# A change to a kernel

A Trainium2 kernel in Tile for eight cores. Each change is traced through the code before it is run; then its result is given, and at the end why.

## The inputs

From the reference program:

~~~python
kernel_name = 'mk_conv_seq_d2_conv_nchw512_64207e'
def setup_float32(seed: int = 0):
    np.random.seed(seed)
    _w = jnp.asarray
    def _rec_inputs():
        import jax
        import jax.numpy as jnp
        _gk = jax.random.key(0)
        x = -0.0002928 + 1 * jax.random.normal(jax.random.fold_in(_gk, 1), (8, 512, 32, 32), jnp.float32)
        return x
    x = _rec_inputs()
    def _L0_conv_setup():
        import jax, jax.numpy as jnp
        import numpy as np
        GROUPS = 8
        N_HEADS = 8
        EPS = 1e-05
        key = jax.random.key(0)
        ks = jax.random.split(key, 3)
        B, C, H, W = (8, 512, 32, 32)
        x = jax.random.normal(ks[0], (B, C, H, W), dtype=jnp.float32)
        qkv_w = jax.random.normal(ks[1], (3 * C, C), dtype=jnp.float32) * (1.0 / np.sqrt(C))
        proj_w = jax.random.normal(ks[2], (C, C), dtype=jnp.float32) * (1.0 / np.sqrt(C))
        return {'x': x, 'norm_gamma': jnp.ones((C,), jnp.float32), 'norm_beta': jnp.zeros((C,), jnp.float32), 'qkv_w': qkv_w, 'qkv_b': jnp.zeros((3 * C,), jnp.float32), 'proj_w': proj_w, 'proj_b': jnp.zeros((C,), jnp.float32)}
    _L0_conv_all = _L0_conv_setup()
    _L0_conv_in = {k: v for k, v in _L0_conv_all.items() if k in ('norm_gamma', 'norm_beta', 'qkv_w', 'qkv_b', 'proj_w', 'proj_b', )}
    del _L0_conv_all
    def _L1_conv_setup():
        import jax, jax.numpy as jnp
        import numpy as np
        EPS = 1e-05
        GROUPS = 8
        NUM_HEADS = 8
        def _group_norm(x, w, b):
            B, C, H, W = x.shape
            xg = x.reshape(B, GROUPS, -1)
            mean = xg.mean(axis=-1, keepdims=True)
            var = xg.var(axis=-1, keepdims=True)
            xn = ((xg - mean) * jax.lax.rsqrt(var + EPS)).reshape(B, C, H, W)
            return xn * w[None, :, None, None] + b[None, :, None, None]
        key = jax.random.key(0)
        ks = jax.random.split(key, 6)
        C = 512
        s = 1.0 / np.sqrt(C)
        return {'x': jax.random.normal(ks[0], (8, C, 32, 32), dtype=jnp.float32), 'gn_w': jnp.ones((C,), jnp.float32), 'gn_b': jnp.zeros((C,), jnp.float32), 'wq': jax.random.normal(ks[1], (C, C), jnp.float32) * s, 'bq': jnp.zeros((C,), jnp.float32), 'wk': jax.random.normal(ks[2], (C, C), jnp.float32) * s, 'bk': jnp.zeros((C,), jnp.float32), 'wv': jax.random.normal(ks[3], (C, C), jnp.float32) * s, 'bv': jnp.zeros((C,), jnp.float32), 'wp': jax.random.normal(ks[4], (C, C), jnp.float32) * s, 'bp': jnp.zeros((C,), jnp.float32)}
    _L1_conv_all = _L1_conv_setup()
    _L1_conv_in = {k: v for k, v in _L1_conv_all.items() if k in ('gn_w', 'gn_b', 'wq', 'bq', 'wk', 'bk', 'wv', 'bv', 'wp', 'bp', )}
    del _L1_conv_all
    return {
        "x": x,
        "L0_conv_norm_gamma": _L0_conv_in["norm_gamma"],
        "L0_conv_norm_beta": _L0_conv_in["norm_beta"],
        "L0_conv_qkv_w": _L0_conv_in["qkv_w"],
        "L0_conv_qkv_b": _L0_conv_in["qkv_b"],
        "L0_conv_proj_w": _L0_conv_in["proj_w"],
        "L0_conv_proj_b": _L0_conv_in["proj_b"],
        "L1_conv_gn_w": _L1_conv_in["gn_w"],
        "L1_conv_gn_b": _L1_conv_in["gn_b"],
        "L1_conv_wq": _L1_conv_in["wq"],
        "L1_conv_bq": _L1_conv_in["bq"],
        "L1_conv_wk": _L1_conv_in["wk"],
        "L1_conv_bk": _L1_conv_in["bk"],
        "L1_conv_wv": _L1_conv_in["wv"],
        "L1_conv_bv": _L1_conv_in["bv"],
        "L1_conv_wp": _L1_conv_in["wp"],
        "L1_conv_bp": _L1_conv_in["bp"],
    }
def setup_inputs():
    return {k: jnp.asarray(v).astype(jnp.bfloat16) for k, v in setup_float32(0).items()}
~~~

## The kernel

This version passes the check below.

~~~python
from contextlib import ExitStack
import concourse.bass as bass
from concourse import mybir
from concourse.masks import make_identity
from concourse.libnrt import PhysicalAddress, get_dma_mask_from_physical, logical_to_physical_core_id
BF = mybir.dt.bfloat16
F32 = mybir.dt.float32
I32 = mybir.dt.int32
ACT = mybir.ActivationFunctionType
ALU = mybir.AluOpType
AX = mybir.AxisListType
ET = mybir.EngineType
P = 128
C = 512
S = 1024
KT = 4
NP = 4
HD = 64
EPS = 1e-5
SCALE = 0.125
LAG = 6
EBUFS = 14
def input_shard_spec():
    return {"x": (("core_a", "core_b", "hbm"), None, None, None)}
def kernel(tc, ins, outs):
    nc = tc.nc
    out = outs[0].rearrange("b c h w -> b c (h w)")
    x_dram = ins["x"].rearrange("b c h w -> (b c) (h w)")
    with ExitStack() as ctx:
        const = ctx.enter_context(tc.sbuf_pool(name="const", bufs=1))
        big = ctx.enter_context(tc.sbuf_pool(name="big", bufs=1))
        act = ctx.enter_context(tc.sbuf_pool(name="act", bufs=1))
        epool = ctx.enter_context(tc.sbuf_pool(name="epool", bufs=14))
        small = ctx.enter_context(tc.sbuf_pool(name="small", bufs=2))
        ps_s = ctx.enter_context(tc.psum_pool(name="ps_s", bufs=2))
        ps_o = ctx.enter_context(tc.psum_pool(name="ps_o", bufs=2))
        ps_m = ctx.enter_context(tc.psum_pool(name="ps_m", bufs=2))
        ctx.enter_context(tc.manual_schedule(engines={ET.PE}))
        x_sb = big.tile([P, KT, S], BF, name="x_sb")
        for kt in range(KT):
            eng = nc.scalar if kt % 2 else nc.sync
            eng.dma_start(out=x_sb[:, kt, :], in_=x_dram[kt * P:(kt + 1) * P, :])
        ident = const.tile([P, P], BF, name="ident")
        make_identity(nc, ident[:])
        half = const.tile([P, KT], F32, name="half")
        nc.gpsimd.memset(half[:], -0.5)
        names = ((("L0_conv_norm_gamma", 4), ("L0_conv_norm_beta", 4), ("L0_conv_qkv_b", 8), ("L0_conv_proj_b", 4)),
                 (("L1_conv_gn_w", 4), ("L1_conv_gn_b", 4), ("L1_conv_bq", 4), ("L1_conv_bk", 4), ("L1_conv_bp", 4)))
        rows, vb = [], []
        for i, bias in enumerate((ins["L0_conv_qkv_b"][2 * C:3 * C], ins["L1_conv_bv"])):
            rw = const.tile([20, P], BF, name=f"rows{i}")
            off = 0
            for name, n in names[i]:
                nc.gpsimd.dma_start(out=rw[off:off + n, :], in_=ins[name][0:n * P].rearrange("(k p) -> k p", p=P))
                off += n
            rows.append(rw)
            t = const.tile([P, C], BF, name=f"vb{i}")
            nc.gpsimd.dma_start(out=t[:], in_=bias.rearrange("(o c) -> o c", o=1).to_broadcast((P, C)))
            vb.append(t)
        wq = [big.tile([P, KT, C], BF, name=f"wq{i}") for i in range(2)]
        wk = [big.tile([P, KT, C], BF, name=f"wk{i}") for i in range(2)]
        wv = [big.tile([P, KT, C], BF, name=f"wv{i}") for i in range(2)]
        wp = [big.tile([P, KT, C], BF, name=f"wp{i}") for i in range(2)]
        W0 = ins["L0_conv_qkv_w"]
        def tload(dst, src):
            nc.sync.dma_start_transpose(out=dst, in_=src[:, :] if not isinstance(src, bass.AP) else src)
        tload(wq[0][:, :, 0:P], W0[0:P, :])
        tload(wk[0][:, :, 0:P], W0[C:C + P, :])
        tload(wv[0][:], W0[2 * C:3 * C, :])
        tload(wq[0][:, :, P:C], W0[P:C, :])
        tload(wk[0][:, :, P:C], W0[C + P:2 * C, :])
        tload(wp[0][:], ins["L0_conv_proj_w"])
        tload(wq[1][:], ins["L1_conv_wq"])
        tload(wk[1][:], ins["L1_conv_wk"])
        tload(wv[1][:], ins["L1_conv_wv"])
        tload(wp[1][:], ins["L1_conv_wp"])
        gmat = const.tile([P, 3, P], F32, name="gmat")
        nc.vector.memset(gmat[:], 0.0)
        for i, wgt in enumerate((1.0 / 64, 0.75 / 64, 1.0 / 65536)):
            for g in range(2):
                nc.vector.memset(gmat[g * 64:g * 64 + 64, i, g * 64:g * 64 + 64], wgt)
        vecs = const.tile([P, 40], F32, name="vecs")
        def load_vecs(i):
            tp = ps_m.tile([P, 512], BF, name="m")
            nc.tensor.transpose(tp[:, 0:20], rows[i][:], ident[0:20, 0:20])
            nc.vector.tensor_copy(vecs[:, i * 20:i * 20 + 20], tp[:, 0:20])
        def keep_warm(n):
            ps = ps_s.tile([P, 2, 512], F32, name="s")
            for i in range(n):
                nc.tensor.matmul(ps[:, i % 2, :], x_sb[:, 0, 0:P], x_sb[:, 0, 0:512], start=True, stop=True, skip_group_check=True)
        gam, bet = [vecs[:, 0:4], vecs[:, 20:24]], [vecs[:, 4:8], vecs[:, 24:28]]
        qb, kb = [vecs[:, 8:12], vecs[:, 28:32]], [vecs[:, 12:16], vecs[:, 32:36]]
        pb = [vecs[:, 16:20], vecs[:, 36:40]]
        recv = big.tile([P, 7, KT, S], BF, name="recv")
        flat = x_sb[:].rearrange("p k s -> p (k s)")
        rflat = recv[:].rearrange("p r k s -> p (r k s)")
        chunks = [(0, 512), (512, 256), (768, 256)]
        ych = {s0: flat[:, KT * s0:KT * (s0 + sl)].rearrange("p (k s) -> p k s", k=KT) for s0, sl in chunks}
        rch = {s0: rflat[:, 7 * KT * s0:7 * KT * (s0 + sl)].rearrange("p (r k s) -> p r k s", r=7, k=KT) for s0, sl in chunks}
        x1 = act.tile([P, KT, S], F32, name="x1")
        recs = const.tile([P, 2, 160], F32, name="recs")
        def finish_norm(li, gp):
            def t(name):
                return small.tile([P, KT], F32, name=name)
            mu, e2, nv, u, ms, y, sc, ym, sh = (t(n) for n in ("mu", "e2", "nv", "u", "ms", "y", "sc", "ym", "sh"))
            nc.vector.tensor_copy(mu[:], gp[:, :, 0])
            nc.vector.tensor_scalar_add(e2[:], gp[:, :, 1], EPS)
            nc.vector.tensor_mul(nv[:], mu[:], mu[:])
            nc.vector.tensor_sub(nv[:], nv[:], e2[:])
            nc.vector.tensor_scalar(u[:], nv[:], -1.0, EPS, ALU.mult, ALU.max)
            nc.gpsimd.tensor_tensor(y[:], u[:], half[:], ALU.pow)
            nc.vector.tensor_mul(ms[:], mu[:], gam[li])
            nc.vector.tensor_mul(sc[:], y[:], gam[li])
            nc.vector.tensor_mul(ym[:], y[:], ms[:])
            nc.vector.tensor_sub(sh[:], bet[li], ym[:])
            return sc, sh
        def apply_norm(xin, sc, sh):
            xn = act.tile([P, KT, S], BF, name="xn")
            for c in range(2):
                cs = slice(c * 512, c * 512 + 512)
                for kt in range(KT):
                    if kt == 3:
                        nc.scalar.activation(xn[:, kt, cs], xin[:, kt, cs], ACT.Identity, bias=sh[:, kt:kt + 1], scale=sc[:, kt:kt + 1])
                    else:
                        nc.vector.tensor_scalar(xn[:, kt, cs], xin[:, kt, cs], sc[:, kt:kt + 1], sh[:, kt:kt + 1], ALU.mult, ALU.add)
            return xn
        def second_moment(st, mv):
            nc.vector.scalar_tensor_tensor(st[:, 1:2], mv[:, 0:1], mv[:, 0:1], mv[:, 1:2], ALU.mult, ALU.add)
        def norm0():
            st = small.tile([P, KT, 2], F32, name="st0")
            bn = small.tile([P, 5, 6], F32, name="bn0")
            acc = small.tile([P, 2, 2], F32, name="acc")
            junk = epool.tile([P, 2, 512], BF, name="e")
            jk = junk[:].rearrange("p a b -> p (a b)")
            def on_dve(kt, pieces, slot):
                for i in range(pieces):
                    nc.vector.bn_stats(bn[:, slot + i, :], x_sb[:, kt, i * 512:i * 512 + 512])
                nc.vector.bn_aggr(st[:, kt, :], bn[:, slot:slot + pieces, :])
                second_moment(st[:, kt, :], st[:, kt, :])
            def on_act(kt, c0, n, i):
                nc.scalar.activation(jk[:, 0:n], x_sb[:, kt, c0:c0 + n], ACT.Identity, accum_out=acc[:, i, 0:1])
                nc.scalar.activation(jk[:, 0:n], x_sb[:, kt, c0:c0 + n], ACT.Square, accum_out=acc[:, i, 1:2])
            on_dve(0, 2, 0)
            on_dve(2, 2, 2)
            on_act(1, 0, S, 0)
            on_dve(3, 1, 4)
            nc.vector.tensor_scalar_mul(st[:, 3, :], st[:, 3, :], 0.5)
            on_act(3, 512, 512, 1)
            nc.vector.tensor_scalar_mul(st[:, 1, :], acc[:, 0, :], 1.0 / S)
            nc.vector.scalar_tensor_tensor(st[:, 3, :], acc[:, 1, :], 1.0 / S, st[:, 3, :], ALU.mult, ALU.add)
            keep_warm(11)
            load_vecs(0)
            gp = ps_m.tile([P, 512], F32, name="m")
            nc.tensor.matmul(gp[:, 0:8], gmat[:, 0, :], st[:].rearrange("p a b -> p (a b)"), start=True, stop=True)
            sc, sh = finish_norm(0, gp[:, 0:8].rearrange("p (k s) -> p k s", k=KT))
            keep_warm(4)
            load_vecs(1)
            keep_warm(4)
            return apply_norm(x_sb, sc, sh)
        bn1 = const.tile([P, KT, 3, 6], F32, name="bn1")
        sum1 = const.tile([P, KT, 2], F32, name="sum1")
        sq1 = const.tile([P, 256], BF, name="sq1")
        def norm1():
            st = small.tile([P, KT, 2], F32, name="st1")
            for kt in range(KT):
                nc.vector.bn_aggr(st[:, kt, :], bn1[:, kt, :, :])
                second_moment(st[:, kt, :], st[:, kt, :])
            gp = ps_m.tile([P, 512], F32, name="m")
            nc.tensor.matmul(gp[:, 0:8], gmat[:, 1, :], st[:].rearrange("p a b -> p (a b)"), start=True, stop=False)
            nc.tensor.matmul(gp[:, 0:8], gmat[:, 2, :], sum1[:].rearrange("p a b -> p (a b)"), start=False, stop=True)
            sc, sh = finish_norm(1, gp[:, 0:8].rearrange("p (k s) -> p k s", k=KT))
            keep_warm(10)
            return apply_norm(x1, sc, sh)
        def layer(li, xn, proj_out, units, chunks):
            q_sb = [act.tile([P, S], BF, name=f"q{p}") for p in range(NP)]
            k_sb = [act.tile([P, S], BF, name=f"k{p}") for p in range(NP)]
            v_sb = act.tile([P, 8, 8, 65], BF, name="v_sb")
            nc.gpsimd.memset(v_sb[:, :, :, 64:65], 1.0)
            o_sb = act.tile([P, 8, C], BF, name="o_sb")
            ot_sb = act.tile([P, KT, S], BF, name="ot_sb")
            groups = []
            clk = {"pe": 0.0, "act": 0.0, "dve": 0.0, "mode": 128}
            misc = [0.0, 0.0]
            ready = {}
            def dve(t, dur):
                clk["dve"] = max(clk["dve"], t) + dur
                return clk["dve"]
            def pe(t, dur, mode=128):
                clk["pe"] = max(clk["pe"], t) + dur + (109 if clk["mode"] != mode else 0)
                clk["mode"] = mode
                return clk["pe"]
            def add(key, mm, evac, t, cols, dur, n=KT):
                groups.append({"key": key, "mm": mm, "evac": evac, "t": t, "cols": cols, "dur": dur, "i": 0, "n": n})
            def addqk(kind, p, c0, cl):
                w, dst, bias = (wk[li], k_sb[p], kb[li]) if kind == "k" else (wq[li], q_sb[p], qb[li])
                def mm(ps, kt):
                    nc.tensor.matmul(ps[:, 0:cl], w[:, kt, p * P:(p + 1) * P], xn[:, kt, c0:c0 + cl], start=kt == 0, stop=kt == KT - 1)
                def evac(ps):
                    nc.vector.tensor_scalar_add(dst[:, c0:c0 + cl], ps[:, 0:cl], bias[:, p:p + 1])
                add((kind, p, c0), mm, evac, 1000.0 * (c0 // 512), cl, 120 + cl * 1.05)
            def addv(p, th):
                def mm(ps, i):
                    t, kt = th * 4 + i // KT, i % KT
                    nc.tensor.matmul(ps[:, i // KT * P:(i // KT + 1) * P], xn[:, kt, t * P:(t + 1) * P], wv[li][:, kt, p * P:(p + 1) * P],
                                     start=i == 0, stop=i == 4 * KT - 1, skip_group_check=True)
                def evac(ps):
                    nc.vector.tensor_tensor(v_sb[:, th * 4:th * 4 + 4, 2 * p:2 * p + 2, 0:64], ps[:].rearrange("p (t h d) -> p t h d", t=4, h=2),
                                            vb[li][:, p * P:(p + 1) * P].rearrange("p (h d) -> p h d", h=2).unsqueeze(1).to_broadcast([P, 4, 2, 64]), ALU.add)
                add(("v", p, th), mm, evac, 1000.0 * th, P, 658, 4 * KT)
            def addproj(ot, s0, sl, t):
                def mm(ps, ct):
                    nc.tensor.matmul(ps[:, 0:sl], wp[li][:, ct, ot * P:(ot + 1) * P], ot_sb[:, ct, s0:s0 + sl], start=ct == 0, stop=ct == KT - 1)
                add(("o", ot, s0), mm, lambda ps: proj_out(ot, s0, sl, ps), t, sl, (65 + sl * 1.3) * (1 if li else 2))
            seen = set()
            for p, s0, sl in units:
                if p not in seen:
                    seen.add(p)
                    addqk("k", p, 0, 512)
                    addqk("q", p, s0, sl)
                    addv(p, 0)
                    addqk("k", p, 512, 512)
                    addv(p, 1)
                else:
                    addqk("q", p, s0, sl)
            steps = [(ui, j) for ui, (p, s0, sl) in enumerate(units) for j in range(8 * sl // 512)]
            nst = len(steps)
            etiles, ops, done_cols, exp_done, pv_done, o_done = {}, {}, {}, {}, {}, {}
            tq = []
            def take_misc(dt, t_done=None):
                return ps_m.tile([P, 512], dt, name="m")
            def group_ready(g):
                return max(g["t"], misc[0]) if g["i"] == 0 else 0.0
            def run_mm(g):
                t0 = group_ready(g)
                if g["i"] == 0:
                    g["ps"] = take_misc(F32)
                    misc.pop(0)
                    misc.append(1e18)
                    g["slot"] = misc
                g["mm"](g["ps"], g["i"])
                end = pe(t0, g["cols"] * 0.514)
                g["i"] += 1
                if g["i"] == g["n"]:
                    g["evac"](g["ps"])
                    end = dve(end + 200, g["dur"])
                    misc[misc.index(1e18)] = end + 100
                    misc.sort()
                    ready[g["key"]] = end + 150
                    groups.remove(g)
            def find(key):
                for g in groups:
                    if g["key"] == key:
                        return g
                return None
            def s_keys(g):
                ui, j = steps[g]
                p, s0, sl = units[ui]
                return ("k", p, j * 512 // sl // 4 * 512), ("q", p, s0)
            def s_ready(g):
                t = 0.0
                for i in (g, g + 1):
                    for key in s_keys(i):
                        if key not in ready:
                            return None
                        t = max(t, ready[key])
                    if i >= EBUFS and i - EBUFS not in pv_done:
                        return None
                if g:
                    t = max(t, exp_done[g - 2] + 150, exp_done[g - 1] + 150 - 380)
                return t
            def s_step(g):
                ui, j = steps[g]
                p, s0, sl = units[ui]
                nt = 512 // sl
                ps = ps_s.tile([P, 2, 512], F32, name="s")
                for i in range(nt):
                    t = j * nt + i
                    for h in range(2):
                        r = slice(h * 64, h * 64 + 64)
                        nc.tensor.matmul(ps[:, h, i * sl:(i + 1) * sl], k_sb[p][r, t * P:(t + 1) * P], q_sb[p][r, s0:s0 + sl], start=i == 0, stop=i == nt - 1, skip_group_check=True)
                end = pe(exp_done[g - 2] + 150 if g > 1 else 0.0, 263, 64)
                e = epool.tile([P, 2, 512], BF, name="e")
                nc.scalar.activation(e[:], ps[:], ACT.Exp, scale=SCALE)
                clk["act"] = exp_done[g] = max(clk["act"], end + 200) + 904
                etiles[g] = e
            def pv_ready(g):
                if g >= nst or g not in exp_done:
                    return None
                ui, j = steps[g]
                p, s0, sl = units[ui]
                t = exp_done[g] + 150
                key = ("v", p, j * 512 // sl // 4)
                if key not in ready:
                    return None
                t = max(t, ready[key])
                if j == 0 and ui:
                    t = max(t, o_done[ui - 1] + 100)
                return t
            def pv_step(g):
                ui, j = steps[g]
                p, s0, sl = units[ui]
                nt = 512 // sl
                nb = sl // P
                t0 = pv_ready(g)
                if j == 0:
                    ops[ui] = [ps_o.tile([P, 512], F32, name="o") for _ in range(2)]
                e = etiles.pop(g)
                last = j == 8 // nt - 1
                for h in range(2):
                    o = ops[ui][h]
                    for i in range(nt):
                        t = j * nt + i
                        for b in range(nb):
                            nc.tensor.matmul(o[:, b * 65:b * 65 + 65], e[:, h, i * sl + b * P:i * sl + (b + 1) * P], v_sb[:, t, 2 * p + h, :], start=t == 0 and b == 0, stop=t == 7, skip_group_check=True)
                    end = pe(t0, 135)
                    if last:
                        ov = o[:, 0:nb * 65].rearrange("p (b d) -> p b d", b=nb)
                        rc = recs[:, li, (ui * 2 + h) * 4:(ui * 2 + h) * 4 + nb]
                        nc.vector.reciprocal(rc, ov[:, :, 64])
                        b0 = s0 // P
                        nc.vector.tensor_tensor(o_sb[:, b0:b0 + nb, (2 * p + h) * 64:(2 * p + h) * 64 + 64], ov[:, :, 0:64], rc.unsqueeze(2).to_broadcast([P, nb, 64]), ALU.mult)
                        o_done[ui] = dve(end + 200, 210 + sl * 0.55)
                pv_done[g] = end
                if last:
                    tq.append(ui)
            def t_ready(ui):
                return max(o_done[ui] + 150, misc[0])
            def transposes(ui):
                p, s0, sl = units[ui]
                nb = sl // P
                t0 = t_ready(ui)
                tp = take_misc(BF)
                for b in range(nb):
                    nc.tensor.transpose(tp[:, b * P:(b + 1) * P], o_sb[:, s0 // P + b, p * P:(p + 1) * P], ident[:])
                nc.vector.tensor_copy(ot_sb[:, p, s0:s0 + sl], tp[:, 0:sl])
                end = dve(pe(t0, nb * 66) + 200, 65 + sl * 0.52)
                misc[0] = end + 100
                misc.sort()
                for (c0, cl) in chunks:
                    ov = min(c0 + cl, s0 + sl) - max(c0, s0)
                    if ov > 0:
                        done_cols[c0] = done_cols.get(c0, 0) + ov
                        if done_cols[c0] == NP * cl:
                            for ot in range(KT):
                                addproj(ot, c0, cl, end + 150)
            sg = pv = 0
            while sg < nst or pv < nst or tq or groups:
                cand = []
                open_g = [g for g in groups if g["i"]]
                urgent = None
                if sg < nst:
                    r = s_ready(sg)
                    if r is not None:
                        cand.append((r, 0, "s"))
                    else:
                        for key in s_keys(sg) + s_keys(sg + 1):
                            urgent = urgent or find(key)
                if tq:
                    cand.append((t_ready(tq[0]), 1, "t"))
                r = pv_ready(pv)
                if r is not None:
                    cand.append((r, 2 if sg - pv > LAG or not groups else 4, "p"))
                elif pv < sg and urgent is None and sg - pv >= LAG:
                    ui, j = steps[pv]
                    p, s0, sl = units[ui]
                    urgent = find(("v", p, j * 512 // sl // 4))
                if groups:
                    g = open_g[0] if open_g else (urgent or groups[0])
                    cand.append((group_ready(g), 3, g))
                now = clk["pe"]
                best = min(cand, key=lambda c: (max(c[0], now), c[1]))
                what = best[2]
                if what == "s":
                    s_step(sg)
                    s_step(sg + 1)
                    sg += 2
                elif what == "t":
                    transposes(tq.pop(0))
                elif what == "p":
                    pv_step(pv)
                    pv += 1
                else:
                    run_mm(what)
        def proj0(ot, s0, sl, ps):
            xs = x1[:, ot, s0:s0 + sl]
            last = s0 == 768
            nc.vector.scalar_tensor_tensor(xs, ps[:, 0:sl], pb[0][:, ot:ot + 1], x_sb[:, ot, s0:s0 + sl], ALU.add, ALU.add,
                                           accum_out=sum1[:, ot, 0:1] if last else None)
            if last:
                nc.scalar.activation(sq1[:], xs, ACT.Square, accum_out=sum1[:, ot, 1:2])
            else:
                for c in range(s0, s0 + sl, 256):
                    nc.vector.bn_stats(bn1[:, ot, c // 256, :], x1[:, ot, c:c + 256])
        units = [(0, 0, 512), (0, 512, 256), (1, 0, 512), (2, 0, 512), (1, 512, 256), (3, 0, 512), (2, 512, 256), (3, 512, 256)]
        units += [(p, 768, 256) for p in range(NP)]
        layer(0, norm0(), proj0, units, chunks)
        groups = [list(range(8))]
        with tc.collective(replica_groups=groups, shared_outs=[recv[:]], sems=8) as cc:
            events = []
            def send(ev, o0, o1, s0, sl):
                yv = ych[s0][:, o0:o1, :]
                for arm in tc.SwitchCoreId([ET.Pool, ET.SP], n=256):
                    lg = arm.logical
                    r = lg % 8
                    node = arm.node_id_4
                    root = logical_to_physical_core_id(lg - r, node)
                    if r == 0:
                        rv = rch[s0][:, :, o0:o1, :]
                        if ev == 0:
                            cc.wait_entry_barrier(synchronizes=[recv[:]])
                        inc = 0
                        for rr in range(1, 8):
                            m = get_dma_mask_from_physical(logical_to_physical_core_id(lg + rr, node), root)
                            inc += bin(m).count("1")
                        nc.sync.dma_start(out=out[0, o0 * P:o1 * P, s0:s0 + sl].rearrange("(n p) s -> p n s", p=P), in_=yv)
                        cc.wait_inc(cc.sems[ev], inc, acquire=[rv])
                        for ot in range(o0, o1):
                            nc.sync.dma_start(out=out[1:8, ot * P:(ot + 1) * P, s0:s0 + sl].rearrange("b p s -> p b s"),
                                              in_=rch[s0][:, :, ot, :])
                    else:
                        pa = PhysicalAddress.from_phys(root, node_id=node)
                        m = get_dma_mask_from_physical(arm.pa.phys, root)
                        cc.remote_dma(rch[s0][:, r - 1, o0:o1, :], yv, remote_sem=cc.sems[ev],
                                      pid=pa.pnc, routing_id=pa.rid, dma_engine_mask=m)
            def proj1(ot, s0, sl, ps):
                nc.vector.scalar_tensor_tensor(ych[s0][:, ot, :], ps[:, 0:sl], pb[1][:, ot:ot + 1], x1[:, ot, s0:s0 + sl], ALU.add, ALU.add)
                n = 1 if s0 == 768 else 2
                if ot % n == n - 1:
                    send(len(events), ot + 1 - n, ot + 1, s0, sl)
                    events.append((ot, s0))
            layer(1, norm1(), proj1, units, chunks)
~~~

## The check

Each version is built for the chip and then run in the instruction-level simulator with its race detector on. The run must end, and the outputs must be finite and agree with the reference within bounds. A version can fail by a data race, a semaphore race, a deadlock, NaN or inf, wrong values, a read of memory that it has not written, or a refusal by the build. The simulator fills memory that was never written with NaN and refuses most reads of bytes that still belong to an earlier tile. Tile gives a tile its slot at its first write; tiles of one tag take their slots in the order in which the code first writes them, while other ready work may be reordered; a deadlock over slots is found when the kernel is built. The race detector takes semaphore waits and drains, with what follows from them, as order. Queue order serves between TensorE's matmuls and transposes, except in the row-tile case below; on another engine it does not order a compute instruction's write after an earlier compute instruction's read, whatever the distance. It also counts as data races, when nothing orders them, two engines on one PSUM bank and 32-partition quadrant, reads included; two matmuls from different row tiles of one tiling mode into one bank and quadrant; and two Pool instructions in which different Q7 cores both read or both write the same 16 partitions, the cores being counted from each operand's start partition. A wait on an engine's compute instruction covers its earlier compute instructions. Most reads of SBUF or PSUM bytes last written under another tensor's name are refused, padding included.

## Change 1, to the kernel above

~~~diff
--- before.py
+++ after.py
@@ -74,9 +74,10 @@
         tload(wk[1][:], ins["L1_conv_wk"])
         tload(wv[1][:], ins["L1_conv_wv"])
         tload(wp[1][:], ins["L1_conv_wp"])
+        chunks = [(0, 512), (512, 256), (768, 128), (896, 128)]
         gmat = const.tile([P, 3, P], F32, name="gmat")
         nc.vector.memset(gmat[:], 0.0)
-        for i, wgt in enumerate((1.0 / 64, 0.75 / 64, 1.0 / 65536)):
+        for i, wgt in enumerate((1.0 / 64, (S - chunks[-1][1]) / S / 64, 1.0 / 65536)):
             for g in range(2):
                 nc.vector.memset(gmat[g * 64:g * 64 + 64, i, g * 64:g * 64 + 64], wgt)
         vecs = const.tile([P, 40], F32, name="vecs")
@@ -94,7 +95,6 @@
         recv = big.tile([P, 7, KT, S], BF, name="recv")
         flat = x_sb[:].rearrange("p k s -> p (k s)")
         rflat = recv[:].rearrange("p r k s -> p (r k s)")
-        chunks = [(0, 512), (512, 256), (768, 256)]
         ych = {s0: flat[:, KT * s0:KT * (s0 + sl)].rearrange("p (k s) -> p k s", k=KT) for s0, sl in chunks}
         rch = {s0: rflat[:, 7 * KT * s0:7 * KT * (s0 + sl)].rearrange("p (r k s) -> p r k s", r=7, k=KT) for s0, sl in chunks}
         x1 = act.tile([P, KT, S], F32, name="x1")
@@ -161,6 +161,7 @@
         sum1 = const.tile([P, KT, 2], F32, name="sum1")
         sq1 = const.tile([P, 256], BF, name="sq1")
         def norm1():
+            flush_late()
             st = small.tile([P, KT, 2], F32, name="st1")
             for kt in range(KT):
                 nc.vector.bn_aggr(st[:, kt, :], bn1[:, kt, :, :])
@@ -171,7 +172,7 @@
             sc, sh = finish_norm(1, gp[:, 0:8].rearrange("p (k s) -> p k s", k=KT))
             keep_warm(10)
             return apply_norm(x1, sc, sh)
-        def layer(li, xn, proj_out, units, chunks):
+        def layer(li, xn, proj_out, units, chunks, after_last=None):
             q_sb = [act.tile([P, S], BF, name=f"q{p}") for p in range(NP)]
             k_sb = [act.tile([P, S], BF, name=f"k{p}") for p in range(NP)]
             v_sb = act.tile([P, 8, 8, 65], BF, name="v_sb")
@@ -211,21 +212,26 @@
                 def mm(ps, ct):
                     nc.tensor.matmul(ps[:, 0:sl], wp[li][:, ct, ot * P:(ot + 1) * P], ot_sb[:, ct, s0:s0 + sl], start=ct == 0, stop=ct == KT - 1)
                 add(("o", ot, s0), mm, lambda ps: proj_out(ot, s0, sl, ps), t, sl, (65 + sl * 1.3) * (1 if li else 2))
-            seen = set()
+            def span(s0):
+                return (0, 512) if s0 < 512 else (512, 256) if s0 < 768 else (768, 256)
+            seen, have_q = set(), set()
             for p, s0, sl in units:
+                q0 = span(s0)
+                if p not in seen:
+                    addqk("k", p, 0, 512)
+                if (p, q0) not in have_q:
+                    have_q.add((p, q0))
+                    addqk("q", p, *q0)
                 if p not in seen:
                     seen.add(p)
-                    addqk("k", p, 0, 512)
-                    addqk("q", p, s0, sl)
                     addv(p, 0)
                     addqk("k", p, 512, 512)
                     addv(p, 1)
-                else:
-                    addqk("q", p, s0, sl)
             steps = [(ui, j) for ui, (p, s0, sl) in enumerate(units) for j in range(8 * sl // 512)]
             nst = len(steps)
             etiles, ops, done_cols, exp_done, pv_done, o_done = {}, {}, {}, {}, {}, {}
             tq = []
+            obank = [0.0, 0.0]
             def take_misc(dt, t_done=None):
                 return ps_m.tile([P, 512], dt, name="m")
             def group_ready(g):
@@ -255,7 +261,7 @@
             def s_keys(g):
                 ui, j = steps[g]
                 p, s0, sl = units[ui]
-                return ("k", p, j * 512 // sl // 4 * 512), ("q", p, s0)
+                return ("k", p, j * 512 // sl // 4 * 512), ("q", p, span(s0)[0])
             def s_ready(g):
                 t = 0.0
                 for i in (g, g + 1):
@@ -293,8 +299,8 @@
                 if key not in ready:
                     return None
                 t = max(t, ready[key])
-                if j == 0 and ui:
-                    t = max(t, o_done[ui - 1] + 100)
+                if j == 0:
+                    t = max(t, obank[0] if sl < 512 else obank[1])
                 return t
             def pv_step(g):
                 ui, j = steps[g]
@@ -302,24 +308,36 @@
                 nt = 512 // sl
                 nb = sl // P
                 t0 = pv_ready(g)
+                two = sl == 512
                 if j == 0:
-                    ops[ui] = [ps_o.tile([P, 512], F32, name="o") for _ in range(2)]
+                    ops[ui] = [ps_o.tile([P, 512], F32, name="o") for _ in range(2 if two else 1)]
+                    for _ in ops[ui]:
+                        obank.pop(0)
+                        obank.append(1e18)
                 e = etiles.pop(g)
                 last = j == 8 // nt - 1
                 for h in range(2):
-                    o = ops[ui][h]
+                    o = ops[ui][h if two else 0]
+                    off = 0 if two else h * nb * 65
                     for i in range(nt):
                         t = j * nt + i
                         for b in range(nb):
-                            nc.tensor.matmul(o[:, b * 65:b * 65 + 65], e[:, h, i * sl + b * P:i * sl + (b + 1) * P], v_sb[:, t, 2 * p + h, :], start=t == 0 and b == 0, stop=t == 7, skip_group_check=True)
+                            nc.tensor.matmul(o[:, off + b * 65:off + b * 65 + 65], e[:, h, i * sl + b * P:i * sl + (b + 1) * P], v_sb[:, t, 2 * p + h, :],
+                                             start=t == 0 and b == 0 and (two or h == 0), stop=t == 7, skip_group_check=True)
                     end = pe(t0, 135)
-                    if last:
-                        ov = o[:, 0:nb * 65].rearrange("p (b d) -> p b d", b=nb)
-                        rc = recs[:, li, (ui * 2 + h) * 4:(ui * 2 + h) * 4 + nb]
-                        nc.vector.reciprocal(rc, ov[:, :, 64])
+                    if last and (two or h == 1):
+                        nh = 1 if two else 2
+                        h0 = h + 1 - nh
                         b0 = s0 // P
-                        nc.vector.tensor_tensor(o_sb[:, b0:b0 + nb, (2 * p + h) * 64:(2 * p + h) * 64 + 64], ov[:, :, 0:64], rc.unsqueeze(2).to_broadcast([P, nb, 64]), ALU.mult)
-                        o_done[ui] = dve(end + 200, 210 + sl * 0.55)
+                        rc = recs[:, li, (ui * 2 + h0) * 4:(ui * 2 + h0) * 4 + nh * nb].rearrange("p (h b) -> p h b", h=nh)
+                        ov = o[:, 0:nh * nb * 65].rearrange("p (h b d) -> p h b d", h=nh, b=nb)
+                        c0 = (2 * p + h0) * 64
+                        dst = o_sb[:, b0:b0 + nb, c0:c0 + nh * 64].rearrange("p b (h d) -> p h b d", h=nh)
+                        nc.vector.reciprocal(rc, ov[:, :, :, 64])
+                        nc.vector.tensor_tensor(dst, ov[:, :, :, 0:64], rc.unsqueeze(3).to_broadcast([P, nh, nb, 64]), ALU.mult)
+                        o_done[ui] = dve(end + 200, 210 + nh * nb * 70)
+                        obank[obank.index(1e18)] = o_done[ui] + 100
+                        obank.sort()
                 pv_done[g] = end
                 if last:
                     tq.append(ui)
@@ -379,23 +397,32 @@
                 elif what == "p":
                     pv_step(pv)
                     pv += 1
+                    if pv == nst and after_last:
+                        after_last()
                 else:
                     run_mm(what)
+        late = []
         def proj0(ot, s0, sl, ps):
             xs = x1[:, ot, s0:s0 + sl]
-            last = s0 == 768
+            i = chunks.index((s0, sl))
+            last = i == len(chunks) - 1
             nc.vector.scalar_tensor_tensor(xs, ps[:, 0:sl], pb[0][:, ot:ot + 1], x_sb[:, ot, s0:s0 + sl], ALU.add, ALU.add,
                                            accum_out=sum1[:, ot, 0:1] if last else None)
             if last:
-                nc.scalar.activation(sq1[:], xs, ACT.Square, accum_out=sum1[:, ot, 1:2])
+                nc.scalar.activation(sq1[:, 0:sl], xs, ACT.Square, accum_out=sum1[:, ot, 1:2])
+            elif i == 0:
+                nc.vector.bn_stats(bn1[:, ot, 0, :], xs)
             else:
-                for c in range(s0, s0 + sl, 256):
-                    nc.vector.bn_stats(bn1[:, ot, c // 256, :], x1[:, ot, c:c + 256])
+                late.append((ot, i, xs))
+        def flush_late():
+            for ot, i, xs in late:
+                nc.vector.bn_stats(bn1[:, ot, i, :], xs)
+            del late[:]
         units = [(0, 0, 512), (0, 512, 256), (1, 0, 512), (2, 0, 512), (1, 512, 256), (3, 0, 512), (2, 512, 256), (3, 512, 256)]
-        units += [(p, 768, 256) for p in range(NP)]
-        layer(0, norm0(), proj0, units, chunks)
+        units += [(p, s0, sl) for s0, sl in chunks[2:] for p in range(NP)]
+        layer(0, norm0(), proj0, units, chunks, flush_late)
         groups = [list(range(8))]
-        with tc.collective(replica_groups=groups, shared_outs=[recv[:]], sems=8) as cc:
+        with tc.collective(replica_groups=groups, shared_outs=[recv[:]], sems=10) as cc:
             events = []
             def send(ev, o0, o1, s0, sl):
                 yv = ych[s0][:, o0:o1, :]
@@ -424,7 +451,7 @@
                                       pid=pa.pnc, routing_id=pa.rid, dma_engine_mask=m)
             def proj1(ot, s0, sl, ps):
                 nc.vector.scalar_tensor_tensor(ych[s0][:, ot, :], ps[:, 0:sl], pb[1][:, ot:ot + 1], x1[:, ot, s0:s0 + sl], ALU.add, ALU.add)
-                n = 1 if s0 == 768 else 2
+                n = 1 if s0 == chunks[-1][0] else 2
                 if ot % n == n - 1:
                     send(len(events), ot + 1 - n, ot + 1, s0, sl)
                     events.append((ot, s0))
~~~

### Trace

1. Hunks in order.
 - `chunks` moves above `gmat` and gains a fourth entry; the second `gmat` weight becomes `(S - chunks[-1][1]) / S / 64`. This touches `ych`, `rch` and `gmat`.
 - `norm1` starts with `flush_late()`.
 - `layer` takes `after_last`.
 - Q groups are keyed by `span(s0)`, with `have_q` suppressing repeats; `s_keys` follows.
 - `obank` replaces the `o_done[ui - 1]` estimate.
 - `pv_step` puts both heads of a narrow unit in one tile of tag "o"; `recs` is addressed in 3-D (`rc`) and `o_sb` in 4-D.
 - `proj0` defers `bn_stats` of the middle chunks into `late`, with `bn1` slots 0, 1, 2.
 - `units` grows to 16; `sems=10`; the `n = 1` test in `proj1` follows the last chunk.

2. Aliased ranges. `ych` covers `KT*s0` to `KT*(s0+sl)`: 0–2048, 2048–3072, 3072–3584, 3584–4096 of `flat`. `rch` ranges are seven times these, ending at 28672 = 7·4·1024. The ranges are disjoint and cover everything. Writes to `ych` come in layer 1, after the residual reads of `x_sb` in `proj0` and the `keep_warm` reads in `norm1`. All are views of `x_sb`, so Tile sees the overlap and orders it.

3. Q groups. First trip: unit (0,0,512) adds k(0,0), q(0,0..512), v(0,0), k(0,512), v(0,1). Middle trip: (1,512,256) gives span (512,256) and adds one q. (0,768,128) adds q over 768..1024 under key `("q", 0, 768)`. Last trips: (p,896,128) gives the same span, already in `have_q`, so nothing is added. Does the step at 896 find a key? `s_keys` gives `span(896)[0]` = 768, which exists. `q_sb[p][r, 896:1024]` was written by that evacuation. Closed.

4. Steps at `sl = 128`: `8 * 128 // 512` = 2 steps and `nt` = 4. The k key is `j*4//4*512`, so 0 for j=0 (tiles 0–3) and 512 for j=1 (tiles 4–7); the v key gives 0 and 1. The total is 4·8 + 4·4 + 8·2 = 64, and every unit has an even count, so the pairs `sg`, `sg + 1` never run past the end. In `s_step`, `i*sl` runs 0,128,256,384 in one 512-column bank per head, with `start` at i=0 only. The two heads are on different row tiles but write different banks (`ps[:, h]`), so there is no row-tile conflict.

5. Both heads in one bank. For `sl = 256`, `off` is 0 then 130, with columns 0–129 and 130–259; for 128 it is 0 then 65. Does head 1 accumulate on stale data? `start=t == 0 and b == 0 and (two or h == 0)` is true only for the first matmul in the tile. The Trainium skill's PSUM page says a first matmul clears the bits of the whole 2 KiB bank over the quadrants written, and later groups on disjoint columns then overwrite where their bits are clear. Each output spans 128 partitions, so all four quadrants are cleared. Head 1 at t=0 overwrites; at j=1 both heads add. A start on head 1 would have been the fault; it is absent. `skip_group_check=True` remains.

6. Evacuation. A narrow unit is read only at h=1 of the last step, after every matmul into that bank. A wide unit reads head 0 while TensorE writes head 1 in the other tile, hence another bank. So no two engines share a bank and quadrant unordered: within one tile, Tile makes VectorE's read wait for the matmuls.

7. Operands. `ov` is `[P, nh, nb, 65]`, `rc` is `[P, nh, nb]`, and `ov[:, :, :, 64]` matches `rc`. `dst` is `o_sb[:, b0:b0+nb, c0:c0+128]` as h, b, d, with element strides 64, 512, 1: heads land at `2p*64` and `(2p+1)*64`, as before. A wide unit gives nh=1 and `h0 = h`. The multiply has one PSUM input and one SBUF input on VectorE, which is legal. It has three free dims, and `addv` already uses that many. For `recs`, ui=15 starts at 120 and ends by 122, below 160; at `sl = 256` the four values fill exactly offsets ui*8 to ui*8+3.

8. Slots of "o". Units alternate between taking two and one of two slots. Could PE stall for ever? PV steps run strictly in `pv` order, so a unit's last matmul is issued before the next unit's first. The only PE wait is for VectorE evacuation of an earlier unit, which needs earlier PE work alone. The first writes of a wide pair come as h=0, h=1, matching the tile order. The loop cannot close on itself.

9. `obank` bookkeeping. A wide unit pops both entries and appends two 1e18, each replaced in its h pass. A narrow unit pops one and replaces it at h=1. At the next j==0 no 1e18 remains, so `index(1e18)` always succeeds and `pv_ready` is finite. These are only timing estimates; real waits come from Tile.

10. Transposes and projection. A 128-wide unit writes `tp[:, 0:128]` and copies the same columns. `done_cols[768]` and `done_cols[896]` each reach 4·128 = `NP * cl`, launching four projections each. Group choice is `groups[0]` unless urgent, so ot runs 0,1,2,3.

11. Statistics. Per ot: chunk 0 writes `bn1` slot 0 with 512 elements (a length `norm0` already uses); chunks 1 and 2 join `late` as i=1 and 2; chunk 3 goes to `sum1`. Is any slot unwritten before `bn_aggr`? `after_last` at `pv == nst` may run before chunk 2's projections, but `norm1` calls `flush_late()` again after `layer` returns and before `bn_aggr`, and `del late[:]` prevents repeats. Each entry is appended after its `x1` write. All twelve slots are filled.

12. Weights. The slots hold 512+256+128 = 896 elements; 896/1024 = 0.875, and `gmat` 1 is 0.875/64. The remaining 128 enter as sums over 65536 = 64·1024. The arithmetic agrees provided `bn_aggr` weighs records by count. Earlier slots were all 256, so equal counts hid this; the Trainium skill does not say how records are weighted. If it did not weigh, the mean and second moment of a 64-channel group would shift only slightly on this near-stationary data. A small residual risk remains.

13. `sq1[:, 0:sl]` writes 128 columns; nothing reads them. `late`, `flush_late` and `chunks` are bound before `norm1` and `proj0` are called.

14. Collective. Events: chunk 0 gives 2, chunk 1 gives 2, chunk 2 gives 2, chunk 3 gives 4, ten in all, indices 0 to 9, matching `sems=10`. Each semaphore serves one event, with one `wait_inc` for the sum of the mask bits of seven senders, so no wait can be met by another event's increments. `cc.wait_entry_barrier` still runs at ev 0. Root receive slices `[:, :, o0:o1, :]` are distinct per event and match the sender's `[:, r - 1, o0:o1, :]`. Whether the builder limits the collective's semaphores is not printed.

15. Weighing. The riskiest new access is head 1's accumulation in the shared bank, closed by the `(two or h == 0)` condition. Next are the unequal `bn_aggr` records, and third the sems count; neither is shown to fail. The forecast is that the version passes.

Verdict before the run: it passes the check (chance of passing: 87 in 100).

### Result

The version passed the check.

## Why change 1 passed

A near version read memory that it had not written, or went out of bounds:

~~~text
concourse.bass_interp.WorkerFailure: Worker process crashed during simulation: 1 (exit code 1), 2 (exit code 1), 3 (exit code 1), 4 (exit code 1), 5 (exit code 1), 6 (exit code 1), 7 (exit code 1), 8 (exit code 1)
Worker 1 raised RuntimeError: Attempt to read data for sbuf tensor bn1_177 (id: 26) accessed memory that's partially uninitialized
(The other workers' errors are in this exception's `raised`, and on stderr.)
~~~

From that version to this one:

~~~diff
--- before.py
+++ after.py
@@ -162,4 +162,5 @@
         sq1 = const.tile([P, 256], BF, name="sq1")
         def norm1():
+            flush_late()
             st = small.tile([P, KT, 2], F32, name="st1")
             for kt in range(KT):
~~~

The place where the near version broke is `bn1`. Before, `proj0` wrote `bn1` at each evacuation except those of the last chunk. Now it writes only slot 0 at once; chunks 1 and 2 go through `late.append((ot, i, xs))`, and their `bn_stats` is emitted only by `flush_late()`.

The first call, `if pv == nst and after_last`, comes when the last PV step is issued. It covers only entries already in `late`. A chunk 2 projection evacuated after that appends to a list which nothing empties again inside `layer`. The loop goes on while `groups` is non-empty, so such evacuations are possible.

The added `flush_late()` at the head of `norm1` runs after layer 0 returns and before `nc.vector.bn_aggr(st[:, kt, :], bn1[:, kt, :, :])`, so all three slots of every `kt` are written.

The near version differs only by that call. Its message names `bn1_177` as "partially uninitialized": some slots were written, others not. The late slots are likely `i = 2`; the message names neither slot nor `kt`. The deciding rule, that a read of unwritten memory fails, comes from the check and the message; the order comes from the code.

The shared PV bank is kept right by `(two or h == 0)`, under the PSUM page's zero-region rule.

On a chip. No chip run of this version is shown, and a pass in the simulator leaves that open.

The trace in hindsight. The forecast was right, and step 11 decided it: it saw that `after_last` may precede chunk 2's projections and that the second flush closes the gap.

Step 8 is false in two phrases. "Units alternate between taking two and one": the widths run 512, 256, 512, 512, 256, 512, 256, 256, then eight of 128, so they do not alternate. "The only PE wait is for VectorE evacuation": PV matmuls also read `e`, written by ScalarE's `Exp`. Its conclusion stands, because PV steps are issued in `pv` order, `pv_ready` admits a step only once it is in `exp_done`, so behind the matmuls that its `Exp` reads, and `s_ready` holds a step back until step `i - EBUFS` is in `pv_done`. Step 10's "Group choice is `groups[0]` unless urgent" leaves out that an open group goes before both (`open_g[0] if open_g`); the order of `ot` stands.

The pass shows that the unequal records of step 12 keep the values within the check's bounds; it does not show that `bn_aggr` weighs records by count, since step 12 expects only a slight shift otherwise. It settles step 14's doubt about `sems=10` being accepted. Both doubts rested on builder or instruction behaviour not printed.

To carry over. When statistics are deferred into a list and flushed at a scheduling milestone, check whether entries can be appended after that flush, and whether another flush stands before the instruction that reads all the slots.
